# A change to a kernel

A Trainium2 kernel in raw Bass. Each change is traced through the code before it is run; then its result is given, and at the end why.

## The inputs

The reference program's inputs, by name, type and shape:

~~~text
x: float32 [8, 512, 512]
ctx_512: float32 [8, 64, 128]
L0_xattn_Wq: float32 [512, 512]
L0_xattn_Wkv_expand: float32 [1024, 128]
L0_xattn_Wout: float32 [512, 512]
L0_ffn_router_w: float32 [8, 512]
L0_ffn_wg: float32 [8, 512, 256]
L0_ffn_wu: float32 [8, 512, 256]
L0_ffn_wd: float32 [8, 256, 512]
L0_ffn_sg_w: float32 [512, 256]
L0_ffn_sg_b: float32 [256]
L0_ffn_su_w: float32 [512, 256]
L0_ffn_su_b: float32 [256]
L0_ffn_sd_w: float32 [256, 512]
L0_ffn_sd_b: float32 [512]
~~~

## The kernel

This version passes the check below. Parts that the changes do not touch are left out, as marked.

~~~python
import concourse.bass as bass
from concourse import mybir
from contextlib import ExitStack
F32 = mybir.dt.float32
F16 = mybir.dt.float16
I32 = mybir.dt.int32
U32 = mybir.dt.uint32
ALU = mybir.AluOpType
ACT = mybir.ActivationFunctionType
AX = mybir.AxisListType
P = 128
B, S, H = 8, 512, 512
NH, HD = 16, 32
SK, L = 64, 128
E, I = 8, 256
C = H // P
CI = I // P
# ... lines 18 to 37 left out
GU = C * 2 * I
WE = GU + CI * H
PIECE = 512
PIECES = WE // PIECE
EXPERT_PARTS = ((0, GU // 2), (GU // 2, GU // 2), (GU, WE - GU))
W_UP = 2.0 ** 14
X_UP = 2.0 ** 11
P_UP = 2.0 ** 14
KV_UP = 2.0 ** 6
Q_DOWN = 2.0 ** -20
XW = 1.0 / (X_UP * W_UP)
M_CTX, M_WK, M_WV, M_WQ, M_WO, M_R, M_GU, M_DOWN, M_BIAS = range(9)
N_MAG = 9
# ... lines 51 to 58 stand in the diff
    xn_dram = nc.dram_tensor("normed_tokens", [TOKENS, ROW], F32, kind="Internal").ap()
    xT_dram = nc.dram_tensor("normed_turned", [TOKENS, 2 * H], F16, kind="Internal").ap()
    mag_dram = nc.dram_tensor("magnitudes", [E * P * 3], F32, kind="Internal").ap()
    stack = ExitStack()
    with stack:
        def sb(name, shape, dt=F32):
            return stack.enter_context(nc.sbuf_tensor(name, shape, dt))
        def sem(name):
            return stack.enter_context(nc.semaphore(name))
        exp_all = sb("exp_all", [P, WE // 2 + E * WE])
        exp_raw = exp_all[:, WE // 2:]
        w_exp = exp_all[:, 0:E * WE].bitcast(F16).rearrange("p (e v w) -> p e v w", e=E, v=2)
        stage = exp_all[:, 4 * WE:]
        at = 0
        staged = []
        for n in (B * 2 * SK, 512, 512, C * H, C * H, WE, C * E):
            staged.append(stage[:, at:at + n])
            at += n
        ctx_sb, wk_sb, wv_sb, wq_raw, wo_raw, sh_raw, r_raw = staged
        ctx_sb = ctx_sb.rearrange("p (b d k) -> p b d k", b=B, d=2)
        w_sh = sb("w_sh", [P, 2, WE], F16)
        w_q = sb("w_q", [P, 2, C * H], F16)
        w_o = sb("w_o", [P, 2, C * H], F16)
        w_r = sb("w_r", [P, 2, C * E], F16)
        sizes = (C * B * SK, B * PAIRS * HD, C * HPC * SK, PAIRS * 2 * VW)
        kv_store = sb("kv_store", [P, sum(sizes)])[:, :]
        k_all, v_all, k_bd, v_bd = [kv_store[:, sum(sizes[:n]):sum(sizes[:n + 1])].bitcast(F16) for n in range(4)]
        k_all = k_all.rearrange("p (v c k) -> p v c k", v=2, c=C)
        v_all = v_all.rearrange("p (v b r d) -> p v b r d", v=2, b=B, r=PAIRS)
        k_bd = k_bd.rearrange("p (v c h k) -> p v c h k", v=2, c=C, h=HPC)
# ... lines 89 to 99 left out
        mag_diag = sb("mag_diag", [MAGS, 3, MAGS])
        ones_rows = sb("ones_rows", [MAGS, P])
        pow2 = sb("pow2", [P, N_MAG])
        inv2 = sb("inv2", [P, N_MAG])
        sc = sb("sc", [P, N_SC])
# ... lines 105 to 111 left out
        xn1T = sb("xn1T", [P, 2, C, P], F16)
        qT = sb("qT", [P, 2, C, P], F16)
# ... lines 114 to 116 left out
        attnT = sb("attnT", [P, 2, C, P], F16)
# ... lines 118 to 120 left out
        xn2T = sb("xn2T", [P, 2, C, P], F16)
# ... lines 122 to 127 left out
        piece = sb("piece", [P, PIECE])
# ... lines 129 to 171 left out
        xgT = [a.rearrange("p (v c q) -> p v c q", v=2, c=C) for a in (
# ... lines 173 to 185 left out
        waits_met = sem("waits_met")
        ctx_in, wq_in, wo_in, wsh_in, bias_in = [sem(n) for n in ("ctx_in", "wq_in", "wo_in", "wsh_in", "bias_in")]
        const_made, const_ready, kv_zeroed = sem("const_made"), sem("const_ready"), sem("kv_zeroed")
        mags_ready, mags_turned, diag_ready, mags_spread, maxima_read, scale_chain, scales_ready = [sem(n) for n in (
            "mags_ready", "mags_turned", "diag_ready", "mags_spread", "maxima_read", "scale_chain", "scales_ready")]
        wq_hi, wq_split, wo_split, wsh_split = [sem(n) for n in ("wq_hi", "wq_split", "wo_split", "wsh_split")]
        k_mm, k_hi, k_split, v_mm, v_hi, v_split, k_bd_ready, v_bd_ready = [sem(n) for n in (
            "k_mm", "k_hi", "k_split", "v_mm", "v_hi", "v_split", "k_bd_ready", "v_bd_ready")]
        expert_in, e_mags, e_mags_stored, e_mags_back, e_chain, e_scales_ready, piece_hi, piece_split = [
            sem(n) for n in ("expert_in", "e_mags", "e_mags_stored", "e_mags_back", "e_chain", "e_scales_ready",
                             "piece_hi", "piece_split")]
        xa_loaded = [sem(f"xa_loaded{i}") for i in range(2)]
        xr_loaded = [sem(f"xr_loaded{i}") for i in range(2)]
        ln_chain = [sem("ln1_chain"), sem("ln2_chain")]
        ln_var = [sem("ln1_var"), sem("ln2_var")]
        ln_eps = [sem("ln1_eps"), sem("ln2_eps")]
        ln_pow = [sem("ln1_pow"), sem("ln2_pow")]
        ln_rstd = [sem("ln1_rstd"), sem("ln2_rstd")]
        xn1_ready, xn1T_mm, xn1T_hi, xn1T_ready, q_mm, qT_hi, qT_ready = [sem(n) for n in (
            "xn1_ready", "xn1T_mm", "xn1T_hi", "xn1T_ready", "q_mm", "qT_hi", "qT_ready")]
        scores_mm, max_ready, shifted, probs_ready = [sem(n) for n in ("scores_mm", "max_ready", "shifted", "probs_ready")]
        probsT_mm, probsT_hi, probsT_ready, av_mm, recip_ready, attn_ready = [sem(n) for n in (
            "probsT_mm", "probsT_hi", "probsT_ready", "av_mm", "recip_ready", "attn_ready")]
        attnT_mm, attnT_hi, attnT_ready, proj_mm, x1_ready, x1b_ready = [sem(n) for n in (
            "attnT_mm", "attnT_hi", "attnT_ready", "proj_mm", "x1_ready", "x1b_ready")]
        xn2_ready, xn2_hi, xn2_parts, xn2_turned, xT_stored, router_mm, logits_ready, logits_stored, base_stored = [
            sem(n) for n in ("xn2_ready", "xn2_hi", "xn2_parts", "xn2_turned", "xT_stored", "router_mm",
# ... lines 213 to 219 stand in the diff
        gather_ready, add_ready, experts_ready, tables_ready = [sem(n) for n in (
            "gather_ready", "add_ready", "experts_ready", "tables_ready")]
        adds_ready, add_turn = sem("adds_ready"), sem("add_turn")
        y_added = [sem(f"y_added{i}") for i in range(2)]
        gathered = [sem(f"gathered{i}") for i in range(4)]
        shared_in = [sem(f"shared_in{i}") for i in range(4)]
        base_back = [sem(f"base_back{i}") for i in range(Y_RING)]
        y_stored = [sem(f"y_stored{i}") for i in range(Y_RING)]
        xg_mm, xgT_hi, xgT_ready, gate_mm, up_mm, silu_ready, hid_ready, hidT_hi, hidT_ready = [
            sem(n) for n in ("xg_mm", "xgT_hi", "xgT_ready", "gate_mm", "up_mm", "silu_ready", "hid_ready", "hidT_hi", "hidT_ready")]
        last_mm, last_hi, last_ready = sem("last_mm"), sem("last_hi"), sem("last_ready")
        parts_hi, parts_ready, hid_turned = sem("parts_hi"), sem("parts_ready"), [sem(f"hid_turned{i}") for i in range(4)]
        wo_scaled, wsh_scaled = sem("wo_scaled"), sem("wsh_scaled")
        hot_at_ready, hot_hi_ready = sem("hot_at_ready"), sem("hot_hi_ready")
        down_mm, y_w_made, y_w_ready, y_ready = [sem(n) for n in (
            "down_mm", "y_w_made", "y_w_ready", "y_ready")]
        def live(tile):
            return not isinstance(tile, int) or 0 <= tile < T
        def wait(eng, semaphore, value):
            if not isinstance(value, int) or value > 0:
# ... lines 240 to 255 left out
        def entry_amid(tile, entry):
            if isinstance(tile, int) and tile > T + 1:
# ... lines 258 to 262 left out
        def ranked(n):
            return n - T if T <= n < ENTRIES else None
        def found(e):
            return None if isinstance(e, int) and not 0 <= e < E else e
        def pieces_at(b, j):
            e = found(b - 3 if j == 0 else b - 2)
            return (None, ()) if e is None or j == 1 else (e, ((4, 5), None, (0, 1), (2, 3))[j])
        def raw_piece(e, k):
            return exp_raw[:, bass.ds(e * WE + k * PIECE, PIECE)]
        def split_piece(e, v, k):
# ... lines 273 to 279 stand in the diff
            blocks = ((b, a, 2),) if z == a + 1 else ((b, a, 1), (b + 1, z, 1))
            for h in range(2):
                rows = slice(SK * h, SK * h + SK)
                for first, at, k in blocks:
                    yield rows, v_all[rows, v, first:first + k, :, :], psum[rows, at:at + k, :].rearrange(
                        "p b (r h d) -> p b r h d", h=2, d=HD)[:, :, :, h, :]
        block = stack.enter_context(nc.Block())
        @block.sync
        def _(sp):
            def load_x(tile, j):
# ... lines 290 to 294 left out
            def load_expert(e, n):
                start, size = EXPERT_PARTS[n]
                wait(sp, expert_in, 16 * (3 * e + n))
                sp.dma_start(exp_raw[:, bass.ds(e * WE + start, size)],
# ... lines 299 to 308 left out
            def step(b, j):
                tile = TPB * b + j
                t3, t5, t6 = tile - 3, tile - 5, tile - 6
                if j == 0 and found(b - 2) is not None:
                    from_dram(b - 2)
                if live(tile + 1) and not (isinstance(b, int) and (b, j) == (0, 0)):
                    load_x(tile + 1, j + 1)
                if live(t3):
                    load_again(t3, j + 1)
# ... lines 318 to 325 left out
                if j == 2 and isinstance(b, int) and b == 2:
# ... lines 327 to 330 left out
                    sp.wait_ge(v_split, VALUE_PARTS)
# ... lines 332 to 382 left out
            sp.dma_start(r_raw, routerT).then_inc(wo_in, 16)
            sp.dma_start(wo_raw, woT).then_inc(wo_in, 16)
            sp.dma_start(sh_raw, shared).then_inc(wsh_in, 16)
# ... lines 386 to 426 left out
        def _(pool):
# ... lines 428 to 457 left out
            def low_piece(e, k):
                pool.wait_ge(piece_hi, 2 * (e * PIECES + k + 1))
                plain(pool)
                pool.tensor_tensor(split_piece(e, 1, k), piece[:, :], split_piece(e, 0, k),
                                   ALU.subtract).then_inc(piece_split, 1)
            def low_weights(dst, scaled, start, size, done):
                pool.tensor_tensor(dst[:, 1, start:start + size], scaled[:, start:start + size],
                                   dst[:, 0, start:start + size], ALU.subtract).then_inc(done, 1)
            def more_weights(tile):
# ... lines 467 to 474 stand in the diff
                    pool.wait_ge(wsh_scaled, 2)
                    low_weights(w_r, r_raw, 0, C * E, wsh_split)
                if tile in (7, 8, 9):
                    for k in range(2 * tile - 14, 2 * tile - 12):
                        pool.wait_ge(wsh_scaled, 2 * (k + 2))
                        low_weights(w_sh, sh_raw, k * PIECE, PIECE, wsh_split)
            def batch_keys(b):
                for h in range(HPC):
                    rows = slice(HD * h, HD * h + HD)
# ... lines 484 to 494 left out
            def step(b, j):
                tile = TPB * b + j
                t2, t3, t4, t5, t6 = [tile - n for n in range(2, 7)]
# ... lines 498 to 500 left out
                if isinstance(tile, int):
                    more_weights(tile)
                if j == 3 and live(t3) and not (isinstance(t3, int) and t3 == 0):
                    wait(pool, av_mm, t3)
                    if isinstance(t3, int):
                        pool.wait_ge(v_split, VALUE_PARTS)
                    pool.wait_ge(ln_rstd[0], tile + 1)
                    batch_values(b)
                if live(t5):
                    pool.wait_ge(xn2_hi, t5 + 1)
                    if j == 3:
                        wait(pool, v_bd_ready, 2 * (b + 1) if live(t3) else 0)
# ... lines 513 to 517 left out
                if j == 1 and live(t2 + 1):
                    wait(pool, scores_mm, t2 + 1)
                    if isinstance(b, int) and b == 0:
# ... lines 521 to 530 left out
                if live(t4):
# ... lines 532 to 534 left out
                    if isinstance(t4, int) and t4 == 0:
# ... lines 536 to 598 left out
        def _(act):
            def copy(dst, src, scale, done):
                act.activation(dst, src, ACT.Copy, scale=scale).then_inc(done, 1)
            def high_values(n):
                act.wait_ge(v_mm, n + 1)
                for rows, dst, src in value_parts(0, n):
                    copy(dst, src, sc[rows, S_V:S_V + 1], v_hi)
            def row_sums(col, src):
                act.activation(hidT[:, :, :, :, :].rearrange("p n v c q -> p (n v c q)")[:, 0:src.shape[-1]], src, ACT.Abs,
                               accum_out=mags[:, col:col + 1]).then_inc(sums_ready, 1)
            def first_weights():
                act.wait_ge(wo_in, 32)
# ... lines 611 to 621 stand in the diff
                here = slice(start, start + size)
# ... lines 623 to 638 stand in the diff
            def expert_sums(e, n):
                act.wait_ge(expert_in, 16 * (3 * e + n + 1))
                wait(act, e_mags, 3 * e + n)
                if n == 0:
                    wait(act, e_mags_stored, 16 * e)
                start, size = EXPERT_PARTS[n]
                plain(act)
                act.activation(sums_out, exp_raw[:, bass.ds(e * WE + start, size)], (ACT.Square, ACT.Square, ACT.Abs)[n],
                               accum_out=emag[:, n:n + 1]).then_inc(e_mags, 1)
            def high_piece(e, k):
                which = 0 if k < GU // PIECE else 1
                esc_now = esc[:, bass.ds(e, 1), which]
                act.wait_ge(e_scales_ready, e + 1)
                wait(act, piece_split, e * PIECES + k)
                plain(act)
                copy(split_piece(e, 0, k), raw_piece(e, k), esc_now, piece_hi)
                copy(piece[:, :], raw_piece(e, k), esc_now, piece_hi)
            def step(b, j):
                tile = TPB * b + j
                t1, t2, t3, t4, t5, t6 = [tile - n for n in range(1, 7)]
                e, pieces = pieces_at(b, j)
# ... lines 660 to 665 stand in the diff
                if live(t3):
                    for n in range(2):
                        act.wait_ge(probsT_mm, 2 * t3 + n + 1)
                        copy(probsT_flat[:, 4 * P * n:4 * P * n + 4 * P], bank(n), P_UP, probsT_hi)
                if live(t1) and not (isinstance(t1, int) and t1 == 0):
                    turn_first(t1)
                if live(t5):
                    act.wait_ge(ln_rstd[1], t5 + 1)
                    wait(act, xn2_stored[(j + 1) % 2], 16 * (TPB // 2 * b + (j - 5) // 2))
                    act.activation(xn2[:, (j + 1) % 2, 0:H], x1, ACT.Identity, bias=rstd[:, 1, 2:3],
                                   scale=rstd[:, 1, 1:2]).then_inc(xn2_ready, 1)
                if live(t5):
                    act.wait_ge(xn2_ready, t5 + 1)
                    wait(act, xn2_turned, 16 * t5)
                    copy(xn2p[:, 0, :], xn2[:, (j + 1) % 2, 0:H], 1.0, xn2_hi)
                if isinstance(t2, int) and t2 == 0:
                    high_values(1)
                if live(tile):
# ... lines 684 to 691 stand in the diff
                    act.wait_ge(router_mm, t6 + 1)
                    wait(act, logits_ready, t6 - 1)
                    copy(logit_terms[:, j % 2, :], psum[:, 6, 0:2 * E], sc[:, S_R:S_R + 1], terms_ready)
                if pieces:
                    high_piece(e, pieces[0])
                entry_amid(tile, entry)
                measured = found(b - 1)
                if measured is not None and j == 1:
                    expert_sums(measured, 0)
                    expert_sums(measured, 1)
                if live(t2):
# ... lines 703 to 709 stand in the diff
                    high_piece(e, pieces[1])
                if isinstance(b, int) and (b, j) == (0, 0):
                    turn_first(0)
                    first_weights()
            def hot_tokens(quad):
                act.wait_ge(hot_at_ready, quad + 1)
                for i in range(4):
                    tok = 4 * quad + i
                    copy(hot_hi[quad % 2][:, :, i, :], hot_hi[quad % 2][:, :, i, :], token_no[:, tok:tok + 1], hot_hi_ready)
            def entry(n):
# ... lines 720 to 733 left out
                if elive(m):
                    wait(act, hid_ready, m)
                    if tm is None:
                        act.wait_ge(gate_mm, m + 1)
                        for o in range(CI):
                            ins = act.activation(silu_g[:, o * P:(o + 1) * P], psum[:, GATE_BANK[m % 2], o * P:(o + 1) * P],
                                                 ACT.Silu, bias=sh_bias[:, o:o + 1], scale=sc[:, S_GU:S_GU + 1])
# ... lines 741 to 743 left out
                        copy(flat(hidT[:, m % 4, 0, :, :]), hid[:, :], sc[:, S_HID:S_HID + 1], hidT_hi)
# ... lines 745 to 756 left out
        def _(dve):
            links = [0]
            def link(ins):
                links[0] += 1
                ins.then_inc(scale_chain, 1)
                dve.wait_ge(scale_chain, links[0])
            def magnitude(col, src):
                dve.tensor_reduce(mags[:, col:col + 1], src, AX.X, ALU.max, apply_absolute_value=True).then_inc(mags_ready, 1)
            def largest(group):
                a, z = GROUPS[group - 1]
                n = z - a
                dve.wait_ge(mags_turned, group)
                link(dve.tensor_reduce(mag_max[0:n, group - 1:group], psum[0:n, MAG_BANK[group - 1], 0:P], AX.X, ALU.max))
                dve.tensor_scalar(mag_diag[0:n, group - 1, 0:n], ident[0:n, 0:n], mag_max[0:n, group - 1:group], None,
                                  ALU.mult).then_inc(diag_ready, 1)
            def spread_maxima(group):
                a, z = GROUPS[group - 1]
                dve.wait_ge(mags_spread, group)
                dve.tensor_scalar(maxima[:, a:z], psum[:, MAG_BANK[group - 1], P:P + z - a], TINY, None, ALU.max
                                  ).then_inc(maxima_read, 1)
            def powers(group):
                a, z = GROUPS[group - 1]
                dve.wait_ge(maxima_read, group)
                link(dve.tensor_scalar(pow2[:, a:z].bitcast(I32), maxima[:, a:z].bitcast(I32), 0x7F800000, None,
                                       ALU.bitwise_and))
                link(dve.tensor_scalar(inv2[:, a:z].bitcast(I32), pow2[:, a:z].bitcast(I32), -1.0, float(0x7F000000),
                                       ALU.mult, ALU.add))
            def col(table, n):
                return table[:, n:n + 1]
            def low(dst, src, scale, high, done):
                dve.scalar_tensor_tensor(dst, src, scale, high, ALU.mult, ALU.subtract).then_inc(done, 1)
            def first_weights():
                dve.wait_ge(wq_in, 16)
                magnitude(M_WQ, wq_raw)
                turn_first(0)
                dve.wait_ge(ctx_in, 64)
                magnitude(M_CTX, staged[0])
                magnitude(M_WK, wk_sb)
                magnitude(M_WV, wv_sb)
# ... lines 796 to 802 stand in the diff
                link(dve.tensor_scalar(col(sc, S_EXP), col(pow2, M_WK), col(pow2, M_CTX), SCALE * XW / (Q_DOWN * KV_UP),
                                       ALU.mult, ALU.mult))
                link(dve.tensor_scalar(col(sc, S_EXP), col(sc, S_EXP), col(pow2, M_WQ), None, ALU.mult))
            def late_scales():
                spread_maxima(2)
                powers(2)
                link(dve.tensor_scalar(col(sc, S_X1), col(pow2, M_WV), col(pow2, M_CTX), 1.0 / (KV_UP * W_UP),
                                       ALU.mult, ALU.mult))
                link(dve.tensor_scalar(col(sc, S_X1), col(sc, S_X1), col(pow2, M_WO), None, ALU.mult))
                link(dve.tensor_scalar(col(sc, S_R), col(pow2, M_R), XW, None, ALU.mult))
                dve.tensor_scalar(inv2[:, M_WO:M_GU], inv2[:, M_WO:M_GU], W_UP, None, ALU.mult).then_inc(scales_ready, 1)
            def low_values(n):
                for i, ((rows, dst, src), (_, high, _)) in enumerate(zip(value_parts(1, n), value_parts(0, n))):
                    dve.wait_ge(v_hi, VALUE_PAIRS[n][2] + i + 1)
                    low(dst, src, sc[rows, S_V:S_V + 1], high, v_split)
            def first_splits():
                for half in range(2):
                    here = slice(half * C * H // 2, (half + 1) * C * H // 2)
                    dve.wait_ge(wq_hi, half + 1)
                    low(w_q[:, 1, here], wq_raw[:, here], col(sc, S_TMP), w_q[:, 0, here], wq_split)
                largest(2)
                dve.wait_ge(k_hi, 1)
# ... lines 825 to 831 stand in the diff
            def second_magnitudes():
# ... lines 833 to 839 stand in the diff
                powers(3)
                link(dve.tensor_scalar(col(sc, S_GU), col(pow2, M_GU), XW, None, ALU.mult))
                link(dve.tensor_scalar(col(sc, S_TMP2), col(pow2, M_BIAS), 2.0, None, ALU.mult))
                link(dve.scalar_tensor_tensor(col(sc, S_TMP2), col(pow2, M_GU), 2.0 ** 10, col(sc, S_TMP2),
                                              ALU.mult, ALU.add))
                g, inv_g = col(sc, S_BASE), col(sc, S_HID)
                link(dve.tensor_scalar(g.bitcast(I32), col(sc, S_TMP2).bitcast(I32), 0x7F800000, None, ALU.bitwise_and))
                link(dve.tensor_scalar(inv_g.bitcast(I32), g.bitcast(I32), -1.0, float(0x7F000000), ALU.mult, ALU.add))
                link(dve.tensor_scalar(inv_g, inv_g, inv_g, 2.0 ** 13, ALU.mult, ALU.mult))
                link(dve.tensor_scalar(inv_g, inv_g, col(sc, S_GU), None, ALU.mult))
                link(dve.tensor_scalar(sh_bias[:, CI:2 * CI], sh_bias[:, CI:2 * CI], col(inv2, M_GU), X_UP * W_UP,
                                       ALU.mult, ALU.mult))
                link(dve.tensor_scalar(g, g, g, 2.0 ** -13 / W_UP, ALU.mult, ALU.mult))
                link(dve.tensor_scalar(g, g, col(pow2, M_DOWN), None, ALU.mult))
                dve.tensor_scalar(inv2[:, M_GU:N_MAG], inv2[:, M_GU:N_MAG], W_UP, None, ALU.mult).then_inc(scales_ready, 1)
# ... lines 855 to 861 left out
            def expert_scales(e, n):
# ... lines 863 to 884 left out
                if n == 6:
                    dve.tensor_scalar(esc[:, bass.ds(e, 1), :].rearrange("p o n -> p (o n)"), i2, W_UP, None, ALU.mult
                                      ).then_inc(e_scales_ready, 1)
            def step(b, j):
                tile = TPB * b + j
                t1, t2, t3, t4 = [tile - n for n in range(1, 5)]
                e = found(b - 1)
                scaled = found(b - 2) if j == 1 else None
                begun = found(b - 2) if j == 0 else None
                if live(tile):
                    dve.wait_ge(xa_loaded[j % 2], 16 * (TPB // 2 * b + j // 2 + 1))
                    stage_stats(0, x_in[:, j % 2, 0:H], tile)
                if live(tile):
                    join_stats(0, tile)
# ... lines 899 to 904 stand in the diff
                                      ALU.subtract).then_inc(attnT_ready, 1)
                if live(t3):
                    for n in range(2):
                        dve.wait_ge(probsT_hi, 2 * t3 + n + 1)
                        low(probsT_flat[:, 8 * P + 4 * P * n:8 * P + 4 * P * n + 4 * P], bank(n), P_UP,
                            probsT_flat[:, 4 * P * n:4 * P * n + 4 * P], probsT_ready)
                if scaled is not None:
                    expert_scales(scaled, 2)
# ... lines 913 to 919 stand in the diff
                if live(t2):
                    dve.wait_ge(scores_mm, t2 + 1)
                    wait(dve, probsT_mm, 2 * t2)
                    scores = bank(2, 2).rearrange("p (h k) -> p h k", k=SK)
                    dve.tensor_reduce(head_max[:, :], scores, AX.X, ALU.max).then_inc(max_ready, 1)
                if scaled is not None:
                    expert_scales(scaled, 4)
                if live(t2):
                    dve.wait_ge(max_ready, t2 + 1)
                    dve.tensor_tensor(probs[:, :, :], scores, head_max[:, :, None].to_broadcast([P, NH, SK]),
                                      ALU.subtract).then_inc(shifted, 1)
                if isinstance(b, int) and (b, j) == (1, 1):
# ... lines 932 to 938 stand in the diff
                    dve.wait_ge(proj_mm, t4 + 1)
                    dve.wait_ge(xr_loaded[j % 2], 16 * (TPB // 2 * b + j // 2 - 1))
                    wait(dve, x1b_ready, t4)
                    wait(dve, xn2_ready, t4)
                    dve.scalar_tensor_tensor(x1, bank(4), col(sc, S_X1), x_in[:, 2 + j % 2, 0:H], ALU.mult,
                                             ALU.add).then_inc(x1_ready, 1)
                    dve.wait_ge(x1_ready, t4 + 1)
                    stage_stats(1, x1, t4)
                if begun is not None:
# ... lines 948 to 950 left out
                if live(t3):
                    dve.wait_ge(av_mm, t3 + 1)
# ... lines 953 to 956 left out
                if live(t3):
                    dve.wait_ge(recip_ready, t3 + 1)
                    wait(dve, attnT_mm, t3)
                    dve.tensor_tensor(attn[:, :, :].rearrange("p (n q) d -> p n q d", n=2), av[:, :, :, 0:HD],
                                      recip[:, :].rearrange("p (n q) -> p n q", n=2)[:, :, :, None].to_broadcast(
                                          [P, 2, NH // 2, HD]), ALU.mult).then_inc(attn_ready, 1)
                if scaled is not None:
                    expert_scales(scaled, 6)
                if isinstance(b, int) and (b, j) == (0, 0):
                    first_weights()
# ... lines 967 to 973 stand in the diff
                if isinstance(b, int) and (b, j) == (1, 1):
                    second_scales()
            route_links = [0]
            def then(ins):
                route_links[0] += 1
                ins.then_inc(route_chain, 1)
                dve.wait_ge(route_chain, route_links[0])
            def by_te(a):
                return a.rearrange("p (t e) -> p t e", **te)
# ... lines 983 to 990 left out
            within, first, lo, hi = [picked[:, n, :, :] for n in (1, 2, 3, 4)]
            exp_f = small[:, 4 * T:4 * T + SLOTS]
            one_expert = y_scale_at
            def pick(values, oneh):
                then(dve.tensor_reduce(best, values, AX.X, ALU.max))
                then(dve.tensor_tensor(by_te(eq), values, over_e(best), ALU.is_equal))
# ... lines 997 to 1024 left out
            def route_places(k, oneh):
# ... lines 1026 to 1028 left out
                then(dve.tensor_reduce(first[:, k, :], by_te(selected), AX.X, ALU.add))
            def route_digits():
# ... lines 1031 to 1035 left out
                then(dve.tensor_tensor(hi, hi, first, ALU.add))
# ... lines 1037 to 1060 left out
            def route_experts():
# ... lines 1062 to 1068 left out
                then(dve.scalar_tensor_tensor(e_scales[:, 2, :], p_gu, 2.0 ** 3 / W_UP, p_gu, ALU.mult, ALU.mult))
# ... lines 1070 to 1111 left out
            def entry(n):
# ... lines 1113 to 1136 left out
                if elive(m):
                    dve.wait_ge(silu_ready, m + 1)
                    dve.wait_ge(up_mm, m + 1)
                    if tm is None:
                        wait(dve, hidT_ready, m)
                        up = psum[:, UP_BANK[m % 2], 0:I]
                        for o in range(CI):
                            here = slice(o * P, (o + 1) * P)
                            ins = dve.scalar_tensor_tensor(hid[:, here], up[:, here], sh_bias[:, CI + o:CI + o + 1],
# ... lines 1146 to 1149 left out
                        low(flat(hidT[:, m % 4, 1, :, :]), hid[:, :], col(sc, S_HID), flat(hidT[:, m % 4, 0, :, :]), hidT_ready)
# ... lines 1151 to 1157 left out
                if kd is not None:
                    k, tk = kd, ranked(kd)
                    dve.wait_ge(down_mm, k + 1)
                    if tk is None:
                        dve.wait_ge(base_back[k % Y_RING], 16 * (k // Y_RING + 1))
                        dve.scalar_tensor_tensor(y[:, k % Y_RING, :], bank(DOWN_BANK[k % 2]), col(sc, S_BASE),
# ... lines 1164 to 1174 left out
        def _(pe):
# ... lines 1176 to 1180 left out
            def product(dst, lhsT, rhs, n, done=None):
                for c in range(n):
                    for a, z in PASSES:
                        last = pe.matmul(dst, lhsT(a, c), rhs(z, c), start=(c == 0 and a == z == 0),
                                         stop=(c == n - 1 and a == 1))
                if done is not None:
                    last.then_inc(done, 1)
            def chunks(t4):
                return lambda v, c: t4[:, v, c, :]
            def columns(w, width, first=0):
# ... lines 1191 to 1200 stand in the diff
                n = z - a
                pe.wait_ge(diag_ready, group)
                pe.matmul(psum[:, MAG_BANK[group - 1], P:P + n], ones_rows[0:n, :], mag_diag[0:n, group - 1, 0:n],
                          start=True, stop=True).then_inc(mags_spread, 1)
            def values(n):
                for i in range(2):
                    last = pe.matmul(bank(value_banks(n)[i]), ctx_sb[:, 2 * VALUE_PAIRS[n][0] + i, :, :].rearrange(
                        "p d k -> p (d k)"), wv_sb, start=True, stop=True)
                last.then_inc(v_mm, 1)
# ... lines 1210 to 1216 stand in the diff
                                     ctx_sb[:, :, 0, :], start=True, stop=True)
                last.then_inc(k_mm, 1)
                turn_magnitudes(2)
                pe.wait_ge(scales_ready, 1)
                values(0)
            def turn_first(tile):
                if isinstance(tile, int) and tile == 1:
                    pe.wait_ge(v_split, 2)
                pe.wait_ge(xn1_ready, tile + 1)
                wait(pe, xn1T_ready, tile)
                transposes(bank(7), xn1[:, :], C, xn1T_mm)
            pe.wait_ge(const_ready, 4)
            def turned(dst, xT, weights, n, done):
                for o in range(n):
                    for c in range(C):
                        for a, z in PASSES:
                            last = pe.matmul(dst[:, o * P:(o + 1) * P], weights(a, c, o), xT[:, z, c, :],
                                             start=(c == 0 and a == z == 0), stop=(c == C - 1 and a == 1))
                last.then_inc(done, 1)
            def step(b, j):
                tile = TPB * b + j
                t1, t2, t3, t4, t5, t6 = [tile - n for n in range(1, 7)]
                if live(t2):
                    pe.wait_ge(xn1T_ready, t2 + 1)
                    wait(pe, qT_ready, t2)
                    if isinstance(b, int) and (b, j) == (1, 2):
                        pe.wait_ge(maxima_read, 3)
                    if isinstance(t2, int) and t2 == 0:
                        pe.wait_ge(wq_split, 2)
# ... lines 1246 to 1274 stand in the diff
                    for c in range(C):
                        dst = psum[:, 2 + c // 2, (c % 2) * 2 * P:(c % 2) * 2 * P + 2 * P]
                        for a, z in PASSES:
                            last = pe.matmul(dst, qT[:, a, c, :], k_bd[:, z, c, :, :].rearrange("p h k -> p (h k)"),
                                             start=(a == z == 0 and (j != 2 or c % 2 == 0)), stop=(a == 1 and j != 2))
                        if j == 2 and c % 2 == 1:
# ... lines 1281 to 1289 stand in the diff
                    pe.wait_ge(xn2_turned, 16 * (t6 + 1))
                    wait(pe, terms_ready, t6)
                    if isinstance(t6, int) and t6 == 0:
                        pe.wait_ge(wsh_split, 1)
                    both_parts = w_r[:, :, :].rearrange("p v (c e) -> p c v e", c=C)
                    for c in range(C):
                        for a in ((0, 1), (1, 0))[c == C - 1]:
                            if a == 0:
                                last = pe.matmul(psum[:, 6, 0:2 * E].rearrange("p (v e) -> p v e", v=2), xn2T[:, 0, c, :],
                                                 both_parts[:, c, :, :], start=(c == 0), stop=(c == C - 1))
                            else:
                                last = pe.matmul(psum[:, 6, 0:E], xn2T[:, 1, c, :], w_r[:, 0, c * E:(c + 1) * E],
                                                 start=False, stop=False)
                    last.then_inc(router_mm, 1)
                if live(t4):
                    pe.wait_ge(attnT_ready, t4 + 1)
                    if isinstance(t4, int) and t4 == 0:
                        pe.wait_ge(wo_split, 4)
                    product(bank(4), chunks(attnT), columns(w_o, H), C, proj_mm)
                if isinstance(b, int) and (b, j) == (1, 1):
                    spread_magnitudes(3)
                if live(t3):
                    pe.wait_ge(probsT_ready, 2 * (t3 + 1))
# ... lines 1313 to 1320 left out
                if isinstance(b, int) and (b, j) == (0, 0):
# ... lines 1322 to 1342 left out
            def expert_part(e, v, first, size):
                return w_exp[:, bass.ds(e, 1), v, first:first + size].rearrange("p o w -> p (o w)")
            def entry(n):
# ... lines 1346 to 1351 left out
                if t is not None:
                    pe.wait_ge(gathered[t % 4], 16 * (t // 4 + 1))
                    wait(pe, xgT_ready, t - 1)
                    transposes(bank(XG_BANK[t % 2]), x_in[:, t % 4, :], C, xg_mm)
                if elive(m):
# ... lines 1357 to 1365 left out
                    else:
                        pe.wait_ge(xgT_ready, tm + 1)
                        e = expert_now[tm % 4]
                        product(bank(GU_BANK[m % 2]), chunks(xgT[m % 4]),
                                lambda v, c: expert_part(e, v, c * 2 * I, 2 * I), C, up_mm)
# ... lines 1371 to 1375 left out
                if k is not None:
# ... lines 1377 to 1386 left out
                    if tk is None:
                        product(bank(DOWN_BANK[k % 2]), chunks(hidT[:, k % 4]), columns(w_sh, H, GU), CI, down_mm)
                    else:
                        e = expert_now[tk % 4]
                        product(bank(DOWN_BANK[k % 2]), chunks(hidT[:, tk % 4]),
                                lambda v, c: expert_part(e, v, GU + c * H, H), CI, down_mm)
# ... lines 1393 to 1430 left out
~~~

## The check

Each version is built for the chip and then run in the instruction-level simulator with its race detector on. The run must end, and the outputs must be finite and agree with the reference within bounds. A version can fail by a data race, a semaphore race, a deadlock, NaN or inf, wrong values, a read of memory that it has not written, or a refusal by the build. The simulator fills memory that was never written with NaN and refuses most reads of bytes that still belong to an earlier tile. The race detector takes semaphore waits and drains, with what follows from them, as order. Queue order serves between TensorE's matmuls and transposes, except in the row-tile case below; on another engine it does not order a compute instruction's write after an earlier compute instruction's read, whatever the distance. It also counts as data races, when nothing orders them, two engines on one PSUM bank and 32-partition quadrant, reads included; two matmuls from different row tiles of one tiling mode into one bank and quadrant; and two Pool instructions in which different Q7 cores both read or both write the same 16 partitions, the cores being counted from each operand's start partition. A wait on an engine's compute instruction covers its earlier compute instructions. Most reads of SBUF or PSUM bytes last written under another tensor's name are refused, padding included.

## Change 1, to the kernel above

~~~diff
--- before.py
+++ after.py
@@ -51,8 +51,8 @@
 GROUPS = ((M_CTX, M_WO), (M_WO, M_GU), (M_GU, N_MAG))
 MAGS = M_WO
 MAG_BANK = (6, 4, 5)
-VALUE_PAIRS = ((0, 6, 0), (3, 2, 2), (1, 4, 4), (2, 4, 8))
-VALUE_PARTS = 12
+VALUE_PAIRS = ((0, 6, 0), (3, 0, 2), (1, 2, 4), (2, 2, 6))
+VALUE_PARTS = 8
 (S_K, S_V, S_EXP, S_X1, S_GU, S_HID, S_BASE, S_R, S_TMP, S_TMP2) = range(10)
 N_SC = 10
 def xattn_moe(nc, x, ctxT, wqT, wkT, wvT, woT, routerT, experts, shared, sh_b, sd_b, out):
@@ -213,7 +213,7 @@
                              "logits_ready", "logits_stored", "base_stored")]
         xn2_stored = [sem(f"xn2_stored{i}") for i in range(2)]
         terms_ready = sem("terms_ready")
-        sums_ready = sem("sums_ready")
+        sums_ready, wq_scale_ready = sem("sums_ready"), sem("wq_scale_ready")
         route_const, route_chain, both_ready, rank_mm = [sem(n) for n in (
             "route_const", "route_chain", "both_ready", "rank_mm")]
         hot_ready, hot_used = sem("hot_ready"), sem("hot_used")
@@ -273,7 +273,7 @@
             return w_exp[:, bass.ds(e, 1), v, k * PIECE:(k + 1) * PIECE].rearrange("p o w -> p (o w)")
         def value_banks(n):
             first = VALUE_PAIRS[n][1]
-            return (first, 6 if first == 4 else first + 1)
+            return (first, first + 1)
         def value_parts(v, n):
             a, z = value_banks(n)
             b = 2 * VALUE_PAIRS[n][0]
@@ -467,8 +467,8 @@
                 if tile == 2:
                     pool.wait_ge(v_split, 2)
                     batch_values(0)
-                if tile in (2, 3):
-                    for k in range(2 * tile - 4, 2 * tile - 2):
+                if tile == 3:
+                    for k in range(4):
                         pool.wait_ge(wo_scaled, 2 * (k + 1))
                         low_weights(w_o, wo_raw, k * PIECE, PIECE, wo_split)
                 if tile == 4:
@@ -611,11 +611,12 @@
                 row_sums(M_WO, wo_raw)
                 act.wait_ge(sums_ready, 1)
                 row_sums(M_R, r_raw)
-                act.wait_ge(scales_ready, 1)
+                act.wait_ge(wq_scale_ready, 1)
                 for half in range(2):
                     here = slice(half * C * H // 2, (half + 1) * C * H // 2)
                     copy(w_q[:, 0, here], wq_raw[:, here], sc[:, S_TMP:S_TMP + 1], wq_hi)
                 act.wait_ge(k_mm, 1)
+                act.wait_ge(scales_ready, 1)
                 copy(k_all[:, 0, :, :].rearrange("p c k -> p (c k)"), bank(0, 4), sc[:, S_K:S_K + 1], k_hi)
                 high_values(0)
             def weight_piece(dst, raw, start, size, which, done):
@@ -623,16 +624,18 @@
                 copy(dst[:, 0, here], raw[:, here], inv2[:, which:which + 1], done)
                 copy(raw[:, here], raw[:, here], inv2[:, which:which + 1], done)
             def more_weights(tile):
-                if tile in (2, 3):
+                if tile == 3:
                     act.wait_ge(scales_ready, 2)
-                    for k in (2 * tile - 4, 2 * tile - 3):
+                    for k in range(2):
                         weight_piece(w_o, wo_raw, k * PIECE, PIECE, M_WO, wo_scaled)
-                if tile == 3:
-                    weight_piece(w_r, r_raw, 0, C * E, M_R, wsh_scaled)
                 if tile in (6, 7, 8):
                     act.wait_ge(scales_ready, 3)
                     for k in (2 * tile - 12, 2 * tile - 11):
                         weight_piece(w_sh, sh_raw, k * PIECE, PIECE, M_GU if k < GU // PIECE else M_DOWN, wsh_scaled)
+            def last_weights():
+                for k in range(2, 4):
+                    weight_piece(w_o, wo_raw, k * PIECE, PIECE, M_WO, wo_scaled)
+                weight_piece(w_r, r_raw, 0, C * E, M_R, wsh_scaled)
             def turn_first(tile):
                 act.wait_ge(xn1T_mm, tile + 1)
                 copy(flat(xn1T[:, 0, :, :]), bank(7), X_UP, xn1T_hi)
@@ -660,6 +663,8 @@
                 if live(t2):
                     act.wait_ge(q_mm, t2 + 1)
                     copy(flat(qT[:, 0, :, :]), bank(5), Q_DOWN, qT_hi)
+                if isinstance(t2, int) and t2 in (1, 2):
+                    high_values(t2 + 1)
                 if live(t4):
                     act.wait_ge(attnT_mm, t4 + 1)
                     copy(flat(attnT[:, 0, :, :]), bank(4), 1.0, attnT_hi)
@@ -684,8 +689,6 @@
                     act.wait_ge(ln_rstd[0], tile + 1)
                     act.activation(xn1[:, :], x_in[:, j % 2, 0:H], ACT.Identity, bias=rstd[:, 0, 2:3],
                                    scale=rstd[:, 0, 1:2]).then_inc(xn1_ready, 1)
-                if isinstance(t2, int) and t2 == 0:
-                    high_values(2)
                 if isinstance(tile, int):
                     more_weights(tile)
                 if live(t6):
@@ -703,7 +706,10 @@
                     act.wait_ge(shifted, t2 + 1)
                     act.activation(probs[:, :, :], probs[:, :, :], ACT.Exp, scale=sc[:, S_EXP:S_EXP + 1]).then_inc(probs_ready, 1)
                 if isinstance(t3, int) and t3 == 0:
-                    high_values(3)
+                    last_weights()
+                if isinstance(tile, int) and tile == 4:
+                    act.wait_ge(wsh_in, 16)
+                    row_sums(M_DOWN, sh_raw[:, GU:WE])
                 if measured is not None and j == 2:
                     expert_sums(measured, 2)
                 if len(pieces) > 1:
@@ -796,7 +802,8 @@
                 largest(1)
                 spread_maxima(1)
                 powers(1)
-                link(dve.tensor_scalar(col(sc, S_TMP), col(inv2, M_WQ), W_UP, None, ALU.mult))
+                dve.tensor_scalar(col(sc, S_TMP), col(inv2, M_WQ), W_UP, None, ALU.mult).then_inc(wq_scale_ready, 1)
+                dve.wait_ge(wq_scale_ready, 1)
                 link(dve.tensor_scalar(col(sc, S_K), col(inv2, M_WK), col(inv2, M_CTX), KV_UP, ALU.mult, ALU.mult))
                 dve.tensor_scalar(col(sc, S_V), col(inv2, M_WV), col(inv2, M_CTX), KV_UP, ALU.mult, ALU.mult
                                   ).then_inc(scales_ready, 1)
@@ -825,7 +832,6 @@
                 low(k_all[:, 1, :, :].rearrange("p c k -> p (c k)"), bank(0, 4), col(sc, S_K),
                     k_all[:, 0, :, :].rearrange("p c k -> p (c k)"), k_split)
                 low_values(0)
-                late_scales()
             def turn_first(tile):
                 dve.wait_ge(xn1T_hi, tile + 1)
                 low(flat(xn1T[:, 1, :, :]), bank(7), X_UP, flat(xn1T[:, 0, :, :]), xn1T_ready)
@@ -833,7 +839,6 @@
                 dve.wait_ge(wsh_in, 16)
                 magnitude(M_GU, sh_raw[:, 0:GU])
             def third_magnitudes():
-                magnitude(M_DOWN, sh_raw[:, GU:WE])
                 dve.wait_ge(bias_in, 32)
                 magnitude(M_BIAS, sh_bias[:, :])
             def second_scales():
@@ -899,6 +904,8 @@
                 if live(t2):
                     dve.wait_ge(qT_hi, t2 + 1)
                     low(flat(qT[:, 1, :, :]), bank(5), Q_DOWN, flat(qT[:, 0, :, :]), qT_ready)
+                if isinstance(t2, int) and t2 in (1, 2):
+                    low_values(t2 + 1)
                 if live(t4):
                     dve.wait_ge(attnT_hi, t4 + 1)
                     dve.tensor_tensor(flat(attnT[:, 1, :, :]), bank(4), flat(attnT[:, 0, :, :]),
@@ -913,7 +920,8 @@
                 if live(t1) and not (isinstance(t1, int) and t1 == 0):
                     turn_first(t1)
                 if isinstance(t2, int) and t2 == 0:
-                    low_values(1)
+                    largest(2)
+                    late_scales()
                 if scaled is not None:
                     expert_scales(scaled, 3)
                 entry_amid(tile, entry)
@@ -932,7 +940,7 @@
                     largest(3)
                     spread_maxima(3)
                 if isinstance(t2, int) and t2 == 0:
-                    low_values(2)
+                    low_values(1)
                 if begun is not None:
                     expert_scales(begun, 0)
                 if live(t4):
@@ -967,7 +975,6 @@
                 if isinstance(b, int) and (b, j) == (0, 1):
                     first_splits()
                 if isinstance(b, int) and (b, j) == (0, 3):
-                    low_values(3)
                     second_magnitudes()
                 if isinstance(b, int) and (b, j) == (1, 0):
                     third_magnitudes()
@@ -1191,10 +1198,10 @@
                 return lambda v, c: w[:, v, first + c * width:first + (c + 1) * width]
             def turn_magnitudes(group):
                 a, z = GROUPS[group - 1]
-                if group == 2:
-                    pe.wait_ge(sums_ready, 2)
-                else:
-                    pe.wait_ge(mags_ready, z if group == 1 else z - 2)
+                if group > 1:
+                    pe.wait_ge(sums_ready, group)
+                if group != 2:
+                    pe.wait_ge(mags_ready, z if group == 1 else z - 3)
                 pe.transpose(psum[0:z - a, MAG_BANK[group - 1], 0:P], mags[:, a:z], ident[:, :]).then_inc(mags_turned, 1)
             def spread_magnitudes(group):
                 a, z = GROUPS[group - 1]
@@ -1210,7 +1217,7 @@
             def first_products():
                 pe.wait_ge(ctx_in, 4 * 16)
                 for c in range(C):
-                    if c == C // 2:
+                    if c == 1:
                         turn_magnitudes(1)
                         spread_magnitudes(1)
                     last = pe.matmul(psum[:, c, :].rearrange("p (b k) -> p b k", b=B), wk_sb[:, c * P:(c + 1) * P],
@@ -1246,29 +1253,32 @@
                     turned(bank(5), xn1T, lambda v, c, o: w_q[:, v, c * H + o * P:c * H + (o + 1) * P], C, q_mm)
                 if isinstance(t2, int) and t2 == 0:
                     spread_magnitudes(2)
+                if isinstance(t2, int) and t2 in (1, 2):
+                    pe.wait_ge(shifted, t2)
+                    values(t2 + 1)
                 if live(t4):
                     pe.wait_ge(attn_ready, t4 + 1)
                     wait(pe, x1_ready, t4)
                     if isinstance(t4, int) and t4 == 0:
-                        pe.wait_ge(v_split, VALUE_PARTS)
+                        pe.wait_ge(maxima_read, 2)
                     transposes(bank(4), attn_flat, C, attnT_mm)
                 if live(t3):
                     pe.wait_ge(probs_ready, t3 + 1)
                     wait(pe, attn_ready, t3)
+                    if isinstance(t3, int) and t3 == 0:
+                        pe.wait_ge(v_split, 4)
                     for n in range(2):
                         transposes(bank(n), probs_flat[:, 4 * P * n:4 * P * n + 4 * P], PAIRS // 2, probsT_mm)
                 if live(t1) and not (isinstance(t1, int) and t1 == 0):
                     turn_first(t1)
                 if isinstance(t2, int) and t2 == 0:
                     pe.wait_ge(k_split, 1)
-                    pe.wait_ge(maxima_read, 2)
                     values(1)
-                    values(2)
                 entry_amid(tile, entry)
                 if live(t2):
                     pe.wait_ge(qT_ready, t2 + 1)
-                    if isinstance(t2, int) and t2 == 0:
-                        pe.wait_ge(v_split, 4)
+                    if isinstance(t2, int) and t2 in (1, 2):
+                        pe.wait_ge(v_split, 4 + 2 * t2)
                     wait(pe, shifted, t2)
                     if j == 2:
                         pe.wait_ge(k_bd_ready, HPC * (b + 1))
@@ -1281,9 +1291,6 @@
                             last = pe.matmul(bank(2 + c // 2).rearrange("p (h k) -> p h k", k=SK), ident16[:, :],
                                              too_late[:, None, :].to_broadcast([P, 2 * HPC, SK]), start=False, stop=True)
                     last.then_inc(scores_mm, 1)
-                if isinstance(b, int) and (b, j) == (0, 3):
-                    pe.wait_ge(v_split, 8)
-                    values(3)
                 if isinstance(b, int) and (b, j) == (1, 1):
                     turn_magnitudes(3)
                 if live(t6):
~~~

### Trace

1. The hunks, in order.
 - Constants: the value pairs move to banks (6,7), (0,1), (2,3), (2,3), with offsets 0, 2, 4, 6; VALUE_PARTS 12 to 8.
 - New semaphore wq_scale_ready.
 - value_banks always returns adjacent banks.
 - Pool: all four w_o low pieces at tile 3.
 - Act first_weights: waits wq_scale_ready, then later scales_ready.
 - Act more_weights: two w_o pieces at tile 3; last_weights holds the other two and w_r.
 - Act step: high_values(2) and (3) move to t2 = 1, 2; last_weights at t3 = 0; row_sums(M_DOWN) at tile 4.
 - DVE: S_TMP signals wq_scale_ready; late_scales leaves first_splits; M_DOWN leaves third_magnitudes; low_values(2), (3) move to t2 = 1, 2; largest(2) and late_scales are added at t2 = 0; low_values(1) moves down; low_values(3) leaves (0,3).
 - PE: turn_magnitudes counts, first_products at c == 1, values(2) and (3) at t2 = 1, 2, and changed v_split and maxima_read waits.

2. Value counts. Every pair now has z == a + 1, so value_parts yields one block and two row halves: 2 parts per pair, 8 in all. The offsets 0, 2, 4, 6 agree with the order 0, 1, 2, 3 in which Act runs high_values (tiles 0, 2, 3, 4) and DVE runs low_values (tiles 1, 2, 3, 4). low_values(2) waits v_hi 5 and 6. The two halves are rows 0-63 and 64-127, hence different quadrants when Act is on one and DVE on the other. The counts hold.

3. Are banks 2 and 3 free for values(2) and (3)? PE does `pe.wait_ge(shifted, t2)` first: at tile 3 shifted 1 means the scores of tile 0 were read. Scores of t2 = 1 then wait v_split 6, and of t2 = 2 v_split 8, which are low_values(2) and (3). Banks 0 and 1: values(1) follows `pe.wait_ge(k_split, 1)`, and the first probsT transposes wait v_split 4. Both sides are closed by waits.

4. Does wq_scale_ready close the S_TMP read? DVE increments it on the S_TMP write; Act waits 1 before the w_q copies. S_K is read only after scales_ready 1, whose DVE increment follows the linked S_K. PE's values(0) still waits scales_ready 1, after maxima_read 1 was met, so bank 6 is free. Closed.

5. Does moving group 1 to c == 1 create a cycle? turn_magnitudes(1) needs mags_ready 4, from CTX, WK, WV and WQ; DVE's printed lines there do not wait on k_mm. No cycle.

6. Tile 3 weights. Pool waits wo_scaled 2, 4, 6, 8. Act gives 4 in more_weights(3) and 4 in last_weights, after the Exp of t2 = 1. That Exp needs DVE and PE work, with v_bd for batch 0 made at Pool's tile 2. PE waits wo_split 4 at tile 4. In the printed lines Pool supplies nothing after more_weights(3) that this Exp needs; lines 498-500 are left out. No cycle is shown.

7. M_DOWN as a row sum. Act increments sums_ready to 3 at tile 4, and PE group 3 waits sums_ready 3 and mags_ready 9 - 3 = 6. The DVE magnitudes are four, then GU and BIAS: six. A sum of absolutes bounds the maximum, so the scaling is safe. The scratch hidT was last written by the M_R sum; Act's scales_ready 2 wait at tile 3 follows that through sums_ready 2, mags_turned and DVE. Counts agree.

8. Now largest(2). The hunk at t2 = 0 adds `largest(2)` and `late_scales()`. The hunk in first_splits starts at line 825 and removes only `late_scales()`. Line 823, `largest(2)`, right before `dve.wait_ge(k_hi, 1)`, is outside every hunk; the line offsets (+7 on both sides of it) show nothing hidden. So largest(2) runs twice: at step (0,1) and at tile 2. Each ends with `.then_inc(diag_ready, 1)`.

9. Values of diag_ready: largest(1) gives 1, the first largest(2) gives 2, the second gives 3, largest(3) gives 4. PE waits `pe.wait_ge(diag_ready, group)`: 1, 2, 3.

10. Does the second largest(2) itself race with spread_magnitudes(2)? PE issues that spread at tile 2 after q_mm and before turn_first(1). DVE's second largest(2) comes after its turn_first(1), which waits xn1T_hi 2, itself after xn1T_mm 2 from PE, later than the spread. The spread is covered, and its start=True clears only bits, as the Trainium skill's PSUM page says, so columns 0:P of bank 4 keep their data. It repeats the same result harmlessly.

11. Group 3. At (1,1), tile 5, PE runs turn_magnitudes(3) into bank 5, then the projection product of t4 = 1 after attnT_ready 2, then spread_magnitudes(3) with diag_ready >= 3. That value stands since tile 2. DVE's largest(3) at tile 5 comes after shifted of t2 = 3: it reads psum bank 5 columns 0:P and writes `mag_diag[0:n, 2, 0:n]`.

12. Does another wait order PE's spread after it? attnT_ready 2 is incremented earlier in DVE's same step, before the scores reduce. Between turn_magnitudes(3) and the spread PE has no other wait on DVE in the printed lines. Nothing orders them.

13. Hence PE's matmul reads mag_diag group 2 while DVE may not have written it, and PE writes bank 5 columns P on while DVE's reduce may be reading columns 0:P of it. The PSUM page counts engines on one bank and quadrant whatever the bytes. The increments all come from DVE in order, so the semaphore itself is not ambiguous; a threshold is simply met too early. If PE wins by much, unwritten mag_diag would be NaN, a later effect.

14. Remaining: bank 4 for the attn transposes waits maxima_read 2, which covers the spread of group 2. Closed.

15. Weighing: steps 8 to 13 give a missing order on every schedule, between DVE largest(3) and PE spread_magnitudes(3), on mag_diag and on bank 5. A data race is forecast; an unwritten read or NaN is possible only if the timing falls that way.

Verdict before the run: it fails with a data race (chance of passing: 5 in 100).

### Result

The version read memory that it had not written, or went out of bounds.

~~~text
RuntimeError: Attempt to read data for sbuf tensor mag_diag (id: 21) accessed memory that's uninitialized
~~~

## Trying a fix

Steps 8 to 13 found it: the uninitialized `mag_diag` is group 3's slice, read by `spread_magnitudes(3)` on `diag_ready` 3, already met by the added `largest(2)`. One call can go; the added one, since PE's group-2 spread must precede DVE's `turn_first(1)`, and removing the old call would deadlock.

~~~diff
--- before.py
+++ after.py
@@ -921,5 +921,4 @@
                     turn_first(t1)
                 if isinstance(t2, int) and t2 == 0:
-                    largest(2)
                     late_scales()
                 if scaled is not None:
~~~

`diag_ready` again reaches 3 only with `largest(3)`, so the group-3 spread follows both the write of `mag_diag` and the reduce on bank 5. `late_scales()` still waits `mags_spread` 2, which PE supplies from the first `largest(2)`. The remaining risk is a fault after tile 5 that the stop hid, such as one in the `M_DOWN` row sum; the counts 3 and 6 agree, so a pass is likely. Chance of passing: 86 in 100.

The patched version passed the check.

The run confirms that the build, the counts and the moved work pass in the simulator without the second call; the patched version was not run on a chip. The patch cures the fault and keeps the move of `late_scales()`, which stays where the change put it. The deadlock named for removing the old call follows from the printed waits, but was not run. Dropping that call and placing the added one before DVE's `turn_first(1)` would likely serve too, untested.

## Why change 1 failed

A wait for at least a count stands for one event only while the increments before it keep their number. One call per group made the count equal the group before the change, and that protected the read. The rule comes from the code. The Trainium skill's architecture page says engines run in parallel and synchronize only through semaphores, so a chip could also read stale SBUF and scale wrongly.

The trace in hindsight. Steps 8 to 12 reach the real cause; the error is the ranking. Step 13 calls an unwritten read "a later effect" met "If PE wins by much", and step 15 makes it depend on timing while forecasting a race. That assumed, without comparing the two queues, that DVE's write would come first or overlap.

The printed order showed the other possibility plainly. After the scores of t2 = 3, PE has only `turn_magnitudes(3)` and the projection before the spread, with waits for `sums_ready`, `mags_ready` and `attnT_ready`. DVE still has the `head_max` reduce, the subtraction and `largest(3)`'s own reduce before its write. Slice 2 of `mag_diag`, which is group 3's and which step 13 calls group 2, has no earlier writer in the printed lines, so a PE read that comes first stops at once on unwritten memory. The code shows that possibility; that PE did come first is known only from the run.

Step 13's PSUM overlap in bank 5 is also unordered in the failing version, but no run reported it. The patched version lacks it, because the wait for 3 then covers `largest(3)`'s reduce.

To carry over. When a call that increments a counting semaphore is moved, check that its old call is gone and recount every later threshold. If the early wait guards a slice that has no earlier writer, weigh an unwritten read as well as a race, by comparing what each queue still has to do before its access.
